# A change to a kernel

A Trainium2 kernel in raw Bass. Each change is traced through the code before it is run; then its result is given, and at the end why.

## The inputs

From the reference program:

~~~python
kernel_name = 'mk_decoder_postln_d1_seqx_r4_542f23'
~~~

The reference program's inputs, by name, type and shape:

~~~text
x: float32 [8, 512, 256]
ctx_1024: float32 [8, 512, 256]
L0_attn_Wqkv: float32 [256, 768]
L0_attn_Wout: float32 [256, 256]
L0_xattn_w_q: float32 [256, 256]
L0_xattn_b_q: float32 [256]
L0_xattn_w_k: float32 [256, 256]
L0_xattn_b_k: float32 [256]
L0_xattn_w_v: float32 [256, 256]
L0_xattn_b_v: float32 [256]
L0_xattn_w_o: float32 [256, 256]
L0_xattn_b_o: float32 [256]
L0_ffn_gate_w: float32 [8, 256]
L0_ffn_we_gate: float32 [8, 256, 256]
L0_ffn_we_up: float32 [8, 256, 256]
L0_ffn_we_down: float32 [8, 256, 256]
L0_ffn_ws_gate: float32 [512, 256]
L0_ffn_ws_up: float32 [512, 256]
L0_ffn_ws_down: float32 [256, 512]
~~~

## The kernel

This version passes the check below. Parts that the changes do not touch are left out, as marked.

~~~python
import concourse.bass as bass
from concourse import mybir
from contextlib import ExitStack
from dataclasses import dataclass, field
import numpy as np
F32 = mybir.dt.float32
F32R = mybir.dt.float32r
ALU = mybir.AluOpType
ACT = mybir.ActivationFunctionType
AX = mybir.AxisListType
P = 128
B, T, D = 8, 512, 256
H, HD = 16, 16
TT = T // P
FC = D // P
HG = 4
NG = H // HG
HM = H // FC
NSC, RING = 3, 4
SKIP_AT, SKIP = 13, 2
LEAD = 7
PV_AT = 2
NM_AT = 1
JOB_AT = 3
STEPS = NG * TT
NMAX = H * TT
EPS = 1e-5
SIDE = 64
NPROD = 3 * HD
HI, LO = 0, 1
SLOTS = 4
WCOL = {n: i * D for i, n in enumerate(("q", "k", "v", "w0", "cq", "ck", "cv", "w1"))}
NW = len(WCOL) * D
FIRST, SECOND = 0, 1
SELF, CROSS = 0, 1
LAG = 2
# ... lines 37 to 51 stand in the diff
    0: [("qf", 0, 1), ("k", 0, 1)], 1: [("nm0", 1, 0)], 2: [("kf", 0, 1), ("q", 1, 1)], 3: [("k", 1, 1)], 4: [("qf", 1, 1)],
    5: [("nm0", 2, 0), ("kf", 1, 1), ("v", 0, 1)], 9: [("nm0", 3, 0)], 10: [("v", 1, 1)], 11: [("x", 0, 2)], 13: [("nm0", 0, 1)],
    15: [("q", 0, 2)],
}
# ... lines 56 to 86 stand in the diff
SPLIT = ("q", "k", "ck", "cq", "xt", "nt0", "nt1", "nm0", "nm1", "x", "c")
def exists(b):
    return not isinstance(b, int) or 0 <= b < B
def shifted(table, k):
    return {s: [(kind, n, k + off) for kind, n, off in table[s] if exists(k + off)] for s in table}
@dataclass
class Half:
    name: str
    table: dict
    before: object
    cur: tuple = None
    nxt: tuple = None
    prv: tuple = None
    older: tuple = None
    tail: tuple = None
    k: object = None
    loads: dict = field(default_factory=dict)
    own: dict = field(default_factory=dict)
    cross: dict = field(default_factory=dict)
    stacks: dict = field(default_factory=dict)
    result: dict = field(default_factory=dict)
    clear: object = None
    def behind(self, s):
        if s:
            return [(*t, self.slots) for t in self.table.get(s - 1, [])]
        return [(*t, self.before.slots) for t in self.before.table.get(STEPS - 1, [])] if self.before else []
    def maxima(self, s):
        if s >= STEPS - LEAD:
            inst, first = self.nxt, TT * (s - (STEPS - LEAD))
        else:
            inst, first = self.cur, TT * (s + LEAD)
        return [(inst, n) for n in range(first, first + TT)] if inst and first < NMAX else []
    def ring_users(self):
        users = []
        for s in range(STEPS):
            turn = self.maxima(s)
            if self.name == "second" and s == SKIP_AT:
                users += [None] * SKIP
            for j in range(HG):
                if turn:
                    users.append(("max", *turn[j]))
                users += [t for t in self.table.get(s, []) if is_job(t[0]) and j == job_at(t[0])]
        return users
    def owners(self):
        last = self.before.owners() if self.before else [None] * RING
        for i, user in enumerate(self.ring_users(), self.base):
            last[i % RING] = user or last[i % RING]
        return last
    @property
    def base(self):
        if self.name in ("first", "second") or not self.before:
            return 0
        return (self.before.base + len(self.before.ring_users())) % RING
    @property
    def slots(self):
        return {u[0:2] if u[0] != "max" else ("max", u[1][0], u[2]): i % RING
                for i, u in enumerate(self.ring_users(), self.base) if u}
def is_job(kind):
    return kind in PER and kind not in ("x", "c")
def job_at(kind):
    return NM_AT if kind in ("nm0", "nm1") else JOB_AT
BANK_AT = {(SELF, 0): 1, (SELF, 1): 2, (CROSS, B - 2): 2, (CROSS, B - 1): 0}
def score_bank(inst, n):
    at = inst[0] if not isinstance(inst[1], int) else BANK_AT.get(inst, inst[0])
    return (n + at) % NSC
def previous(inst):
    a, b = inst
    if a == SELF:
        before = (CROSS, b - 3) if exists(b - 3) else (SELF, b - 1)
    else:
        before = (SELF, b + LAG) if exists(b + LAG) else (CROSS, b - 1)
    return alive(before)
def values_room(inst):
    return 2 if isinstance(inst[1], int) and inst in ((SELF, 1), (CROSS, B - 2)) else inst[0]
def alive(inst):
    return inst if exists(inst[1]) else None
def stacks_of(cur, nxt, prv):
    return {0: (cur, prv, 3), 4: (nxt, cur, 0), 8: (nxt, cur, 1), 12: (nxt, cur, 2)}
def first(k, before=None):
    cur, nxt, prv = alive((SELF, k)), alive((CROSS, k - 2)), alive((CROSS, k - 3))
    return Half("first", shifted(TASKS[FIRST], k), before, cur, nxt, prv, alive((SELF, k - 1)), prv,
                k=k, loads={2: [("x", k + 1), ("xin", k)]}, cross={1: (k - 2, 0), 6: (k - 2, 1)},
                stacks=stacks_of(cur, nxt, prv), result={14: k - 3}, clear=k)
def second(k, before=None):
    cur, nxt, prv = alive((CROSS, k - 2)), alive((SELF, k + 1)), alive((SELF, k))
    return Half("second", shifted(TASKS[SECOND], k), before, cur, nxt, prv, alive((CROSS, k - 3)), prv,
                k=k, loads={2: [("c", k - 1)]}, own={3: (k + 1, 0), 7: (k + 1, 1)}, stacks=stacks_of(cur, nxt, prv))
def before_loop():
# ... lines 175 to 179 left out
    s0, s1, s2, c0 = (SELF, 0), (SELF, 1), (SELF, 2), (CROSS, 0)
# ... lines 181 to 189 left out
def behind_loop():
    s7, c4, c5, c6, c7 = (SELF, B - 1), (CROSS, B - 4), (CROSS, B - 3), (CROSS, B - 2), (CROSS, B - 1)
    seventh = first(B - 1, second(B - 2))
    seventh.table = {**seventh.table, **shifted(S7, B - 1)}
# ... lines 194 to 203 left out
def upto_x1b(b):
    return b * (TT + 1) + TT
# ... lines 206 to 209 left out
def attention_phase(nc, x, xT, cT, w_att, tables, b_cols, bo_rows, x2, hbm_self, hbm_cross, slots_x, sums):
    with ExitStack() as ctx:
# ... lines 212 to 228 left out
        res = sb("res", [P, TT, D])
        rot = res[:, :, :].rearrange("p (a u) d -> p a (u d)", a=2)
# ... lines 231 to 238 left out
        x1 = sb("x1", [P, TT, D])
        x1b = sb("x1b", [P, TT, D])
        x1c = sb("x1c", [P, TT, D])
        st6 = sb("st6", [P, TT, 6])
        mv = sb("mv", [P, TT, 2])
        rstd = sb("rstd", [P, TT, 1])
# ... lines 245 to 253 left out
        w_hi, w_ready, consts = sem("w_hi"), sem("w_ready"), sem("consts")
        consts_dma = sem("consts_dma")
        in_sem = {n: sem(f"{n}_in") for n in ("x", "c", "xin")}
        job_done = {k: sem(f"{k}_done") for k in PER if k not in ("x", "c")}
        read = {k: sem(f"{k}_read") for k in job_done}
# ... lines 259 to 268 left out
        rden_done, stat_done, mv_done, var_done, rstd_done, ln_done = (
            [sem(f"{n}{a}") for a in range(2)] for n in ("rden", "stat", "mv", "var", "rstd", "ln"))
        x1b_done, x2_out, cleared = sem("x1b_done"), sem("x2_out"), sem("cleared")
# ... lines 272 to 282 left out
        def wait_done(eng, s, kind, b, n):
            if exists(b):
                eng.wait_ge(s, upto(kind, b, n))
# ... lines 286 to 293 left out
        def _(sp):
            for a in (SELF, CROSS):
# ... lines 296 to 316 left out
                for r, (qp, kp) in enumerate(((HI, HI), (HI, LO), (LO, HI))):
                    for s, part in ((0, qp), (1, kp)):
                        src = (hbm_cross if a else hbm_self)[m, rows, 2 * s + part, :]
                        for par in range(2):
                            row = SIDE * par + HD * r
                            sp.dma_start(qk[row:row + HD, s, 2 * g:2 * g + 2, :].bitcast(F32),
                                         src.rearrange("(h y d) t -> y d h t", y=2, d=HD)[par]).then_inc(stack_in[a][g], 16)
            def stacked(a, b, m):
                if isinstance(b, int) and b:
                    for g in (2 * m, 2 * m + 1):
                        sp.wait_ge(stack_in[a][g], b * 192)
            spare_rows = [rows[B * T:, :].rearrange("(k p a) d -> k p a d", k=B, p=SPARE_P) for rows in (sums, x2)]
            shares = slots_x.rearrange("g p t d -> (g p t) d").rearrange("(k p a) d -> k p a d", k=B, p=P)
            def load(name, b):
                if name == "x":
                    if exists(b - 3):
                        wait_alone(sp, lo_done["c"], upto("c", b - 3, 0), consts_dma, 48)
                    elif b:
                        sp.wait_ge(lo_done["x"], upto("x", b - 1, 0))
                    sp.dma_start(raw[:, :, :], xT[b, :, :, :]).then_inc(in_sem["x"], 16)
                elif name == "c":
                    if exists(b + LAG):
                        wait_alone(sp, lo_done["x"], upto("x", b + LAG, 0), consts_dma, 48)
                    else:
                        sp.wait_ge(lo_done["c"], upto("c", b - 1, 0))
                    sp.dma_start(raw[:, :, :], cT[b, :, :, :]).then_inc(in_sem["c"], 16)
                else:
                    if exists(b - 1):
                        wait_alone(sp, read["w0"], upto("w0", b - 1, 1), consts_dma, 48)
                    sp.dma_start(xin[:, :, :], x[b, :, :, :]).then_inc(in_sem["xin"], 16)
            def half(h):
                if h.name == "second" and isinstance(h.k, int) and h.k == -1:
                    sp.wait_ge(consts, 6)
                    sp.wait_ge(w_hi, 1)
                    sp.wait_ge(w_ready, 1)
                for s in range(STEPS):
                    if s in h.cross and exists(h.cross[s][0]):
                        b, m = h.cross[s]
                        stacked(CROSS, b, m)
                        sp.wait_ge(lo_done["cq"], upto("cq", b, m))
                        sp.wait_ge(lo_done["ck"], upto("ck", b, m))
                        sp.dma_start(hbm_cross[m], stage[:, m, :, :].bitcast(F32)).then_inc(cross_out[m], 16)
                    for kind, n, b in h.table.get(s, []):
                        if kind in ("nm0", "nm1"):
                            mrows(int(kind[2]), b, n)
                    if s in h.own and exists(h.own[s][0]):
                        b, m = h.own[s]
                        stacked(SELF, b, m)
                        sp.wait_ge(lo_done["k"], upto("k", b, m))
                        sp.dma_start(hbm_self[m], stage[:, m, :, :].bitcast(F32)).then_inc(self_out[m], 16)
                    for name, b in h.loads.get(s, []):
                        if exists(b):
                            load(name, b)
                    if s == 10 and h.clear is not None:
                        sp.dma_start(shares[h.clear, :, :, :], zeros[:, :].unsqueeze(1).to_broadcast([P, CLEAR, ROW])) \
                            .then_inc(cleared, 16)
                        for rows in spare_rows:
                            sp.dma_start(rows[h.clear, :, :, :],
                                         zeros[0:SPARE_P, 0:D].unsqueeze(1).to_broadcast([SPARE_P, SPARE_A, D])) \
                                .then_inc(cleared, 16)
                    if s in h.result and exists(h.result[s]):
                        b = h.result[s]
                        wait_alone(sp, ln_done[CROSS], b * TT + TT, consts_dma, 48)
                        sp.dma_start(x2_rows[b, :, :, :], res[:, :, :]).then_inc(x2_out, 16)
                    if s in h.stacks and h.stacks[s][0]:
                        stack(*h.stacks[s])
            every_period(sp, half)
            sp.wait_ge(x2_out, B * 16)
            sp.wait_ge(cleared, 3 * B * 16)
        @block.gpsimd
        def _(pool):
            nc.gpsimd.memset(ident[:, :], 0.0).then_inc(consts, 1)
            pool.wait_ge(consts, 1)
            nc.gpsimd.affine_select(out=ident[:, :], in_=ident[:, :], compare_op=ALU.not_equal, fill=1.0,
                                    base=0, pattern=[[-1, P]], channel_multiplier=1).then_inc(consts, 1)
            nc.gpsimd.memset(mhalf[:, :, :], -0.5).then_inc(consts, 1)
            nc.gpsimd.memset(eps[:, :, :], EPS).then_inc(consts, 1)
            nc.gpsimd.memset(one[:, :], 1.0).then_inc(consts, 1)
# ... lines 395 to 400 stand in the diff
                nc.gpsimd.tensor_tensor(out, value, high.bitcast(F32), ALU.subtract).then_inc(lo_done[kind], 1)
            def half(h):
                for s in range(STEPS):
                    for kind, n, b in h.table.get(s, []):
                        if kind in ("q", "k"):
                            c = 0 if kind == "q" else 1
                            pool.wait_ge(read[kind], upto(kind, b, n))
                            nc.gpsimd.tensor_tensor(rot[:, c, :], rot[:, c, :], trig[:, 1, :], ALU.mult) \
                                .then_inc(sin_done[kind], 1)
                            pool.wait_ge(sin_done[kind], upto(kind, b, n))
                            nc.gpsimd.tensor_tensor(cosq[:, c, :], cosq[:, c, :], rot[:, c, :], ALU.add) \
                                .then_inc(roped[kind], 1)
                        if kind in ("qf", "kf"):
                            c = 0 if kind == "qf" else 1
                            split_lo(kind[0], b, n, stage[:, n, 2 * c + LO, :], cosq[:, c, :], stage[:, n, 2 * c, :])
                        if kind == "x":
                            split_lo("x", b, 0, xf[:, LO, :, :], raw[:, :, :], xf[:, HI, :, :])
                        if kind == "c":
                            split_lo("c", b, 0, cf[:, LO, :, :], raw[:, :, :], cf[:, HI, :, :])
                        if kind in ("w0", "w1"):
                            a, at = int(kind[1]), slice(2 * n, 2 * n + 2)
                            pool.wait_ge(mv_done[a], b * TT + 2 * n + 2)
                            nc.gpsimd.tensor_tensor(rstd[:, at, :], mv[:, at, 1:2], eps[:, at, :], ALU.add) \
                                .then_inc(var_done[a], 1)
                            pool.wait_ge(var_done[a], upto(kind, b, n))
                            nc.gpsimd.tensor_tensor(rstd[:, at, :], rstd[:, at, :], mhalf[:, at, :], ALU.pow) \
                                .then_inc(rstd_done[a], 1)
                        if kind == "x1b" and exists(b - 1):
                            wait_done(pool, read["w1"], "w1", b - 2, 1)
                            wait_alone(pool, x1b_done, upto_x1b(b - 1), consts, 6)
                            nc.gpsimd.tensor_tensor(x1c[:, :, :].rearrange("p t d -> p (t d)"), x1b[:, :, :].rearrange("p t d -> p (t d)"),
                                                    zeros[:, 0:1].to_broadcast([P, TT * D]), ALU.add).then_inc(x1b_done, 1)
                        if kind == "x1b" and exists(b):
                            pool.wait_ge(ln_done[SELF], b * TT + TT)
                            if exists(b - 1):
                                wait_alone(pool, x1b_done, upto_x1b(b - 1) + 1, consts, 6)
                            for t in range(TT):
                                nc.gpsimd.tensor_tensor(x1b[:, t, :], x1[:, t, :], bo[:, :], ALU.add) \
                                    .then_inc(x1b_done, 1)
            every_period(pool, half)
        @block.scalar
        def _(act):
            act.wait_ge(consts, 5)
            nc.scalar.activation(qk[96:P, 1, :, :].rearrange("p h t -> p (h t)"), one[96:P, :].to_broadcast([P - 96, H // 2 * T]),
                                 ACT.Copy).then_inc(w_hi, 1)
            for a in (SELF, CROSS):
                act.wait_ge(raw_w[a], 16)
                nc.scalar.activation(w[:, HI, :, columns(a)], staged_w(a), ACT.Copy).then_inc(w_hi, 1)
            act.wait_ge(consts_dma, 48)
            def split_hi(kind, b, n, out, value, bias=None):
                if kind in job_done and kind not in ("q", "k"):
                    act.wait_ge(job_done[kind], upto(kind, b, n))
                if bias is None:
                    ins = nc.scalar.activation(out, value, ACT.Copy)
                else:
                    ins = nc.scalar.activation(out, value, ACT.Identity, bias=bias)
                ins.then_inc(hi_done[kind], 1)
            def mrow_wait(inst, g):
                a, b = inst
                act.wait_ge(mrow_in[a][g % 2], b * 128 + (g // 2) * 64 + 64)
            def head_outputs(inst, before, g):
                a, b = inst
                act.wait_ge(pv_done[a], b * STEPS + TT * g + TT)
                if before:
                    act.wait_ge(job_done[f"ot{before[0]}"], before[1] * TT + TT)
                nc.scalar.activation(ot[:, g, :], ps_out[:, :], ACT.Copy).then_inc(oev_done[a], 1)
            def stage_free(b, n):
                if exists(b + LAG):
                    act.wait_ge(self_out[n], (b + LAG) * 16 + 16)
                else:
                    act.wait_ge(cross_out[n], b * 16)
            def room_free(inst):
                before = previous(inst)
                if before:
                    act.wait_ge(job_done[f"w{before[0]}"], upto(f"w{before[0]}", before[1], 1))
            def task(kind, n, b, slot):
                if kind in ("qf", "kf"):
                    act.wait_ge(roped[kind[0]], upto(kind[0], b, n))
                    if exists(b - 3):
# ... lines 480 to 484 left out
                if kind in ("v", "cv"):
                    a = SELF if kind == "v" else CROSS
                    room = values_room((a, b))
                    held = b - 2 if isinstance(b, int) and room != 2 and values_room((a, b - 1)) == 2 else b - 1
                    if exists(held) and room != 2:
                        act.wait_ge(pv_done[a], held * STEPS + STEPS)
                    act.wait_ge(job_done[kind], upto(kind, b, n))
# ... lines 492 to 494 left out
                if kind == "x":
                    act.wait_ge(in_sem["x"], b * 16 + 16)
                    wait_done(act, job_done["v"], "v", b - 1, 1)
                    split_hi("x", b, 0, xf[:, HI, :, :], raw[:, :, :])
                if kind == "c":
                    act.wait_ge(in_sem["c"], b * 16 + 16)
                    wait_done(act, job_done["cv"], "cv", b - 1, 1)
                    split_hi("c", b, 0, cf[:, HI, :, :], raw[:, :, :])
                if kind == "ck":
                    stage_free(b, n)
                    split_hi(kind, b, n, stage[:, n, 2, :], bank(slot), bcol[:, 1, n:n + 1])
                if kind == "cq":
                    stage_free(b, n)
                    split_hi(kind, b, n, stage[:, n, 0, :], bank(slot), bcol[:, 0, n:n + 1])
                if kind == "nt1":
                    room_free((CROSS, b))
                    split_hi(kind, b, n, nf[:, HI, n, :], bank(slot), bcol[:, 2, n:n + 1])
                if kind == "nt0":
                    room_free((SELF, b))
                    split_hi(kind, b, n, nf[:, HI, n, :], bank(slot))
                if kind == "xt":
                    wait_done(act, job_done["cq"], "cq", b - 1, 1)
# ... lines 517 to 525 left out
            def half(h):
                if h.name == "own0":
                    act.wait_ge(w_ready, 5)
                for s in range(STEPS):
                    for kind, n, b, slots in h.behind(s):
                        if kind not in ("nm0", "nm1"):
                            task(kind, n, b, slots.get((kind, n)))
                    for j in range(HG):
                        if j == NM_AT + 1:
                            for kind, n, b in h.table.get(s, []):
                                if kind in ("nm0", "nm1"):
# ... lines 537 to 540 left out
                            if j == 0:
                                if s >= 2:
                                    act.wait_ge(pv_done[a], b * STEPS + s - 1)
                                elif h.prv:
                                    act.wait_ge(pv_done[h.prv[0]], h.prv[1] * STEPS + STEPS - 1 + s)
                            nc.scalar.activation(prob[:, s % 2, j, :], ps_sc[:, score_bank(h.cur, HG * s + j), :],
                                                 ACT.Exp, scale=HD ** -0.5).then_inc(exp_done[a], 1)
                    if s == 0 and h.tail:
                        head_outputs(h.tail, h.older, NG - 1)
                    if h.cur and s % TT == 0 and s:
                        head_outputs(h.cur, h.prv, s // TT - 1)
            every_period(act, half)
        @block.vector
        def _(dve):
            nc.vector.memset(qk[32:SIDE, 1, :, :].bitcast(F32), 1.0).then_inc(w_ready, 1)
            for a in (SELF, CROSS):
                dve.wait_ge(w_hi, 2 + a)
                nc.vector.tensor_tensor(w[:, LO, :, columns(a)], staged_w(a), w[:, HI, :, columns(a)].bitcast(F32),
                                        ALU.subtract).then_inc(w_ready, 1)
                nc.vector.memset(va[:, a, :, :, HD:2 * HD], 1.0).then_inc(w_ready, 1)
            dve.wait_ge(consts_dma, 48)
            def split_lo(kind, b, n, out, high, value, bias=None):
                dve.wait_ge(hi_done[kind], upto(kind, b, n))
                if bias is None:
                    ins = nc.vector.tensor_tensor(out, value, high.bitcast(F32), ALU.subtract)
                else:
                    ins = nc.vector.scalar_tensor_tensor(out=out, in0=value, scalar=bias, in1=high.bitcast(F32),
                                                         op0=ALU.add, op1=ALU.subtract)
                ins.then_inc(read[kind], 1)
            def maximum(inst, before, n, slot):
                (a, b), g = inst, n // (HG * TT)
                par, pair, c = place_of(n)
                r = 2 * TT * par + TT * (pair % 2) + c
                dve.wait_ge(smax_done[a], b * NMAX + n + 1)
                if n % (HG * TT) == 0:
                    if g >= 2:
                        dve.wait_ge(job_done[f"nm{a}"], upto(f"nm{a}", b, g - 2))
                    elif before:
                        dve.wait_ge(job_done[f"nm{before[0]}"], upto(f"nm{before[0]}", before[1], g + 2))
                nc.vector.tensor_reduce(nm[:, g % 2, r:r + 1], bank(slot), axis=AX.X, op=ALU.max,
                                        negate=True).then_inc(max_done[a], 1)
            def task(kind, n, b, slot):
                if kind in ("q", "k"):
                    c = 0 if kind == "q" else 1
                    if n:
                        dve.wait_ge(lo_done[kind], upto(kind, b, n - 1))
                    elif exists(b - 1):
                        dve.wait_ge(lo_done[kind], upto(kind, b - 1, 1))
                    if n == 0 and exists(b - 4):
                        dve.wait_ge(x2_out, (b - 4) * 16 + 16)
                    if n == 0 and exists(b - 3):
                        dve.wait_ge(ln_done[SELF], (b - 2) * TT + TT)
                    dve.wait_ge(job_done[kind], upto(kind, b, n))
                    nc.vector.tensor_tensor(cosq[:, c, :], bank(slot), trig[:, 0, :], ALU.mult)
                    nc.vector.stream_shuffle(rot[:, c, :], bank(slot), [p ^ 1 for p in range(32)]) \
                        .then_inc(read[kind], 1)
                if kind == "ck":
                    split_lo(kind, b, n, stage[:, n, 3, :], stage[:, n, 2, :], bank(slot), bcol[:, 1, n:n + 1])
                if kind == "cq":
                    split_lo(kind, b, n, stage[:, n, 1, :], stage[:, n, 0, :], bank(slot), bcol[:, 0, n:n + 1])
                if kind == "nt0":
                    split_lo(kind, b, n, nf[:, LO, n, :], nf[:, HI, n, :], bank(slot))
                if kind == "nt1":
                    split_lo(kind, b, n, nf[:, LO, n, :], nf[:, HI, n, :], bank(slot), bcol[:, 2, n:n + 1])
                if kind == "xt":
                    split_lo(kind, b, n, xg[:, LO, n, :], xg[:, HI, n, :], bank(slot))
                if kind in ("nm0", "nm1"):
                    split_lo(kind, b, n, mst[:, n % 2, LO, :], mst[:, n % 2, HI, :],
                             bank(slot)[0:HG * TT, 0:P])
                if kind in ("ot0", "ot1"):
                    a = int(kind[2])
                    heads = bank(slot).rearrange("p (h e) -> p h e", h=H)
                    if n == 0:
                        before = previous((a, b))
                        if before:
                            dve.wait_ge(job_done[f"nt{before[0]}"], upto(f"nt{before[0]}", before[1], 1))
                    dve.wait_ge(job_done[kind], upto(kind, b, n))
                    nc.vector.reciprocal(rden[:, n, :], heads[:, :, HD]).then_inc(rden_done[a], 1)
                    dve.wait_ge(rden_done[a], upto(kind, b, n))
# ... lines 620 to 625 stand in the diff
                        dve.wait_ge(in_sem["xin"], b * 16 + 16)
                        wait_done(dve, roped["k"], "k", b + 1 if exists(b - 1) else b + 2, 1)
                        if not exists(b + 1) and n == 0:
                            dve.wait_ge(x2_out, (b - 3) * 16 + 16)
                    else:
                        dve.wait_ge(x1b_done, upto_x1b(b) + 1)
                        if n == 0:
                            dve.wait_ge(ln_done[SELF], (b + LAG if exists(b + LAG) else B - 1) * TT + TT)
                        if n == 0 and not exists(b + LAG + 1):
                            dve.wait_ge(x2_out, (b - 1) * 16 + 16)
                    dve.wait_ge(job_done[kind], upto(kind, b, n))
                    nc.vector.tensor_tensor(res[:, at, :], bank(slot).rearrange("p (t n) -> p t n", t=2),
                                            (x1c if a else xin)[:, at, :], ALU.add).then_inc(read[kind], 1)
                    dve.wait_ge(read[kind], upto(kind, b, n))
                    for t in (2 * n, 2 * n + 1):
                        nc.vector.bn_stats(st6[:, t, :], res[:, t, :]).then_inc(stat_done[a], 1)
# ... lines 642 to 657 stand in the diff
                    turn = h.maxima(s)
                    for kind, n, b, of in h.behind(s):
                        if kind not in ("nm0", "nm1"):
                            task(kind, n, b, of.get((kind, n)))
                    for j in range(HG):
                        if j == NM_AT + 1:
                            for kind, n, b in h.table.get(s, []):
                                if kind in ("nm0", "nm1"):
                                    task(kind, n, b, slots[kind, n])
                        if turn:
                            inst, n = turn[j]
                            maximum(inst, h.prv if inst is h.cur else h.cur or h.prv, n, slots["max", inst[0], n])
            every_period(dve, half)
        @block.tensor
        def _(pe):
            pe.wait_ge(w_ready, 2)
            pe.wait_ge(consts, 6)
            pe.wait_ge(w_hi, 1)
            def products(out, pairs):
                parts = [(a, b) for a, b in ((HI, HI), (HI, LO), (LO, HI))]
                for n, (l, r) in enumerate(pairs):
                    for k, (a, b) in enumerate(parts):
                        ins = nc.tensor.matmul(out, l(a), r(b), start=(n == 0 and k == 0),
                                               stop=(n == len(pairs) - 1 and k == len(parts) - 1))
                return ins
            def free(user):
                if user and user[0] == "max":
                    (a, b), n = user[1:]
                    pe.wait_ge(max_done[a], b * NMAX + n + 1)
                elif user:
                    kind, n, b = user
                    pe.wait_ge(read[kind], upto(kind, b, n))
            def by_feature(kind, n, slot, src):
                c = WCOL[kind] + P * n
                return products(bank(slot), [(lambda a, f=f: w[:, a, f, c:c + P], lambda p, f=f: src[:, p, f, :])
                                                for f in range(FC)])
            def by_token(kind, n, slot, src):
                c = WCOL[kind]
                for part in range(2):
                    t = P * (2 * n + part)
                    ins = products(bank(slot)[:, D * part:D * part + D],
                                   [(lambda a, f=f: src[:, a, f, t:t + P], lambda p, f=f: w[:, p, f, c:c + D])
                                    for f in range(FC)])
                return ins
            def turn(n, slot, src):
                for t in range(TT):
                    ins = nc.tensor.transpose(bank(slot)[:, P * t:P * t + P], src[:, t, P * n:P * n + P], ident[:, :])
                return ins
            def job(kind, n, b, slot):
                if kind in ("q", "k", "v"):
                    pe.wait_ge(lo_done["x"], upto("x", b, 0))
                    ins = (by_token if kind == "v" else by_feature)(kind, n, slot, xf)
                elif kind in ("ck", "cv"):
                    pe.wait_ge(lo_done["c"], upto("c", b, 0))
                    ins = (by_token if kind == "cv" else by_feature)(kind, n, slot, cf)
                elif kind == "cq":
                    pe.wait_ge(lo_done["xt"], upto("xt", b, 1))
                    ins = by_feature(kind, n, slot, xg)
                elif kind in ("ot0", "ot1"):
                    pe.wait_ge(oev_done[int(kind[2])], b * NG + NG)
                    for g in range(NG):
                        ins = nc.tensor.transpose(bank(slot)[:, P * g:P * g + P], ot[:, g, P * n:P * n + P], ident[:, :])
                elif kind in ("nt0", "nt1"):
                    a = kind[2]
                    pe.wait_ge(read[f"ot{a}"], upto(f"ot{a}", b, TT - 1))
                    ins = turn(n, slot, on)
                elif kind in ("w0", "w1"):
                    a = kind[1]
                    pe.wait_ge(lo_done[f"nt{a}"], upto(f"nt{a}", b, 1))
                    ins = by_token(kind, n, slot, nf)
                elif kind == "xt":
                    pe.wait_ge(ln_done[SELF], b * TT + TT)
                    ins = turn(n, slot, x1)
                else:
                    a = int(kind[2])
                    pe.wait_ge(max_done[a], b * NMAX + (n + 1) * HG * TT)
                    ins = nc.tensor.transpose(bank(slot)[0:HG * TT, 0:P], nm[:, n % 2, :], ident[:, :])
                ins.then_inc(job_done[kind], 1)
# ... lines 736 to 756 left out
            def head_outputs(inst, before, s):
                (a, b), g, c = inst, s // TT, s % TT
                pe.wait_ge(exp_done[a], b * NMAX + HG * s + HG)
                if s == 0:
                    v = "cv" if a else "v"
# ... lines 762 to 772 left out
            def half(h):
                if h.name == "own0":
                    pe.wait_ge(w_ready, 5)
                if h.name == "own1":
                    pe.wait_ge(consts, 7)
# ... lines 778 to 804 left out
I = 256
# ... lines 806 to 833 left out
def moe_phase(nc, x2, slots_x, sums, w_moe, w_gate, index, numbers, out):
    with ExitStack() as ctx:
# ... lines 836 to 839 left out
        w1 = sb("we1", [P, 2, 3, FC, I], F32R)
# ... lines 841 to 844 left out
        before = sb("before", [P, P], BF16)
# ... lines 846 to 860 left out
        mv = sb("mv2", [P, 2, TT, 2])
        rstd = sb("rstd2", [P, 2, TT, 1])
# ... lines 863 to 876 left out
        with nc.sbuf_tensor("we", [P, 3, 2, 3, FC, I], F32R) as shared_room:
            w0, w2, w3 = (shared_room[:, k, :, :, :, :] for k in range(3))
        weights = (w0, w1[:, :, :, :, :], w2, w3)
# ... lines 880 to 889 left out
        w_hi, w_lo, consts, ready = sem("we_hi"), sem("we_lo"), sem("consts2"), sem("ready")
# ... lines 891 to 904 left out
        both_done, total_done, moments_done, rstd_done, norm_done = (
# ... lines 906 to 1018 left out
        def _(pool):
            nc.gpsimd.memset(ident[:, :], 0.0).then_inc(consts, 1)
            nc.gpsimd.memset(before[:, :], 1.0).then_inc(consts, 1)
            nc.gpsimd.memset(ones[:, :], 1.0).then_inc(consts, 1)
            nc.gpsimd.memset(mhalf[:, :, :], -0.5).then_inc(consts, 1)
            nc.gpsimd.memset(eps[:, :, :], EPS).then_inc(consts, 1)
            nc.gpsimd.memset(xin[:, :, :, D:ROW], 0.0).then_inc(consts, 1)
            nc.gpsimd.memset(mone[:, :, :], -1.0).then_inc(consts, 1)
            pool.wait_ge(consts, 7)
            nc.gpsimd.affine_select(out=ident[:, :], in_=ident[:, :], compare_op=ALU.not_equal, fill=1.0,
                                    base=0, pattern=[[-1, P]], channel_multiplier=1).then_inc(consts, 1)
            nc.gpsimd.affine_select(out=before[:, :], in_=before[:, :], compare_op=ALU.is_gt, fill=0.0,
                                    base=0, pattern=[[1, P]], channel_multiplier=-1).then_inc(consts, 1)
            pool.wait_ge(consts, 9)
# ... lines 1033 to 1041 left out
            def add(kk, j):
                g, c, e = chunk_of(kk, j), j % NCH, 2 * kk + j // NCH
                if c == 0 and is_chunk(g - 2 * NCH):
                    for n in range(NCH):
                        wait_alone(pool, added[n], 16 * CT * (e - 1), consts, 9)
                wait_alone(pool, picked, PICKS * (g + 1), consts, 9)
                wait_alone(pool, ym_done, out_of_chunk(g, CT - 1), consts, 9)
# ... lines 1049 to 1062 left out
            for n in range(B):
# ... lines 1064 to 1069 left out
                nc.gpsimd.tensor_tensor(shift[:, q, :, :], mv[:, q, :, 0:1], mone[:, :, :], ALU.mult).then_inc(rstd_done, 1)
                nc.gpsimd.tensor_tensor(rstd[:, q, :, :], mv[:, q, :, 1:2], eps[:, :, :], ALU.add).then_inc(rstd_done, 1)
                pool.wait_ge(rstd_done, 4 * n + 2)
                nc.gpsimd.tensor_tensor(rstd[:, q, :, :], rstd[:, q, :, :], mhalf[:, :, :], ALU.pow) \
                    .then_inc(rstd_done, 1)
                pool.wait_ge(rstd_done, 4 * n + 3)
                nc.gpsimd.tensor_tensor(shift[:, q, :, :], shift[:, q, :, :], rstd[:, q, :, :], ALU.mult) \
                    .then_inc(rstd_done, 1)
        @block.scalar
        def _(act):
# ... lines 1080 to 1119 left out
            act.wait_ge(consts, 9)
# ... lines 1121 to 1183 left out
            def norm(n):
                act.wait_ge(rstd_done, 4 * n + 4)
                for t in range(TT):
                    nc.scalar.activation(total(n)[:, t, :], total(n)[:, t, :], ACT.Identity, scale=rstd[:, n % 2, t, :],
# ... lines 1188 to 1202 left out
        def _(dve):
# ... lines 1204 to 1206 left out
            nc.vector.tensor_tensor(wg[:, LO, :, :], wgraw[:, :, :], wg[:, HI, :, :].bitcast(F32), ALU.subtract) \
                .then_inc(ready, 1)
            def split_lo(at, par, n):
                dve.wait_ge(w_hi, n + 2)
                nc.vector.tensor_tensor(weights[at][:, LO, :, :, :].rearrange("p a f i -> p (a f i)"),
                                        wraw[:, par, :, :, :].rearrange("p a f i -> p (a f i)"),
                                        weights[at][:, HI, :, :, :].rearrange("p a f i -> p (a f i)").bitcast(F32),
                                        ALU.subtract).then_inc(w_lo, 1)
            def x_lo(i, f):
                dve.wait_ge(xhi_done, i * FC + f + 1)
                nc.vector.tensor_tensor(xf[:, i, LO, f, :], ps_t[:, 0, :], xf[:, i, HI, f, :].bitcast(F32),
                                        ALU.subtract).then_inc(xlo_done, 1)
# ... lines 1219 to 1236 left out
            def choose(i):
# ... lines 1238 to 1241 left out
                v.tensor_tensor(shifted, logits, wide(mx), ALU.subtract).then_inc(shift_done, 1)
# ... lines 1243 to 1245 left out
                step(v.tensor_tensor(s, e, wide(inv), ALU.mult))
                step(v.tensor_reduce(top1, s, axis=AX.X, op=ALU.max))
                step(v.tensor_tensor(eq, s, wide(top1), ALU.is_equal))
                step(v.tensor_tensor(cand, eq, number, ALU.mult))
                step(v.tensor_reduce(j1, cand, axis=AX.X, op=ALU.min))
                step(v.tensor_tensor(one, number, wide(j1), ALU.is_equal))
                step(v.scalar_tensor_tensor(out=rest, in0=one, scalar=-2.0, in1=s, op0=ALU.mult, op1=ALU.add))
                step(v.tensor_reduce(top2, rest, axis=AX.X, op=ALU.max))
                step(v.tensor_tensor(eq, rest, wide(top2), ALU.is_equal))
                step(v.tensor_tensor(cand, eq, number, ALU.mult))
# ... lines 1256 to 1261 left out
                step(v.tensor_tensor(weight, s, wide(inv), ALU.mult))
# ... lines 1263 to 1268 left out
            def place(i):
                q, done = i % HELD, [CHOSEN + 1]
                step = make_step(i, done)
                step(v.tensor_scalar(past, pos, float(CAP), float(PLACES), ALU.is_ge, ALU.mult))
                step(v.tensor_tensor(pos, pos, first_place, ALU.add))
                step(v.tensor_tensor(pos, pos, past, ALU.add))
                step(v.tensor_tensor(prod[:, :, :, :].rearrange("p c t e -> p c (t e)"),
                                     choice[:, :, :, :].rearrange("p c t e -> p c (t e)"),
                                     pos.rearrange("p t e -> p (t e)").unsqueeze(1).to_broadcast([P, 2, TT * NE]),
                                     ALU.mult))
# ... lines 1279 to 1287 left out
            def product(j, c):
# ... lines 1289 to 1294 left out
                nc.vector.tensor_tensor(h[:, c, :], ps_gu[:, 2 * c + 1, :], sg[:, c, :], ALU.mult).then_inc(h_done, 1)
            def h_lo(j, c):
                dve.wait_ge(hhi_done, of_job(j, c))
                nc.vector.tensor_tensor(hf[:, j % 2, LO, c, :], h[:, c, :], hf[:, j % 2, HI, c, :].bitcast(F32),
                                        ALU.subtract).then_inc(hlo_done, 1)
# ... lines 1300 to 1319 left out
            def pick(g, c, e):
# ... lines 1321 to 1325 left out
                nc.vector.scalar_tensor_tensor(out=extra[:, :, :], in0=number_of, scalar=0.0, in1=spare[:, c, :, :],
                                               op0=ALU.is_equal, op1=ALU.mult).then_inc(picked, 1)
# ... lines 1328 to 1331 left out
            def chunk_lo(g, p):
                dve.wait_ge(xhi_done, TURNS + g + 1)
                x_part = xf[:, B - 2 + p, :, :, 0:CH]
                nc.vector.tensor_tensor(x_part[:, LO, :, :], ps_t[:, p, :].rearrange("p (f t) -> p f t", f=FC),
                                        x_part[:, HI, :, :].bitcast(F32), ALU.subtract).then_inc(xlo_done, 1)
            def chunk(kk, j):
# ... lines 1338 to 1344 left out
                nc.vector.tensor_tensor(h[:, p, :], ps_gu[:, 2 * p + 1, :], sg[:, p, :], ALU.mult).then_inc(h_done, 1)
                dve.wait_ge(hhi_done, of_chunk(g))
                nc.vector.tensor_tensor(hf[:, p, LO, :, 0:CH], h[:, p, :].rearrange("p (c t) -> p c t", c=IC),
                                        hf[:, p, HI, :, 0:CH].bitcast(F32), ALU.subtract).then_inc(hlo_done, 1)
# ... lines 1349 to 1355 left out
            def moments(n):
# ... lines 1357 to 1373 left out
                for t in range(TT):
                    dve.wait_ge(moments_done, 2 * TT * n + TT + t)
                    nc.vector.bn_aggr(mv[:, q, t, :], st6[:, q, t, :]).then_inc(moments_done, 1)
# ... lines 1377 to 1384 left out
        def _(pe):
            pe.wait_ge(consts, 9)
# ... lines 1387 to 1568 left out
~~~

## The check

Each version is built for the chip and then run in the instruction-level simulator with its race detector on. The run must end, and the outputs must be finite and agree with the reference within bounds. A version can fail by a data race, a semaphore race, a deadlock, NaN or inf, wrong values, a read of memory that it has not written, or a refusal by the build. The simulator fills memory that was never written with NaN and refuses most reads of bytes that still belong to an earlier tile.

## Change 1, to the kernel above

~~~diff
--- before.py
+++ after.py
@@ -37,15 +37,15 @@
 TASKS = {
     FIRST: {
         0: [("ck", 0, -2)], 1: [("nm0", 1, 0), ("ot1", 0, -3)], 2: [("ot1", 1, -3), ("cq", 1, -2)],
-        3: [("ot1", 2, -3), ("ck", 1, -2)], 4: [("ot1", 3, -3), ("cv", 0, -2)], 5: [("nm0", 2, 0), ("cv", 1, -2)], 7: [("nt1", 0, -3)],
-        8: [("nt1", 1, -3)], 9: [("nm0", 3, 0), ("w1", 0, -3)], 10: [("w1", 1, -3)], 11: [("x", 0, 1)],
-        12: [("ln1", 0, -3), ("xt", 0, -1)], 13: [("nm1", 0, -2), ("xt", 1, -1), ("x1b", 0, -1)], 15: [("q", 0, 1)],
+        3: [("ot1", 2, -3), ("ck", 1, -2)], 4: [("ot1", 3, -3), ("cv", 0, -2)], 5: [("nm0", 2, 0), ("cv", 1, -2)], 6: [("x", 0, 1)], 7: [("nt1", 0, -3)],
+        8: [("nt1", 1, -3)], 9: [("nm0", 3, 0), ("w1", 0, -3)], 10: [("w1", 1, -3)], 11: [("ln1", 0, -3)],
+        12: [("ln1", 1, -3), ("xt", 0, -1)], 13: [("nm1", 0, -2)], 14: [("xt", 1, -1)], 15: [("q", 0, 1)],
     },
     SECOND: {
         0: [("qf", 0, 1), ("k", 0, 1)], 1: [("nm1", 1, -2), ("ot0", 0, 0)], 2: [("kf", 0, 1), ("ot0", 1, 0), ("q", 1, 1)],
         3: [("ot0", 2, 0), ("k", 1, 1)], 4: [("qf", 1, 1), ("ot0", 3, 0)], 5: [("nm1", 2, -2), ("kf", 1, 1), ("v", 0, 1)],
-        6: [("nt0", 0, 0)], 7: [("nt0", 1, 0)], 8: [("w0", 0, 0)], 9: [("nm1", 3, -2), ("w0", 1, 0)], 10: [("v", 1, 1)],
-        11: [("ln0", 0, 0)], 12: [("c", 0, -1)], 13: [("nm0", 0, 1)], 15: [("cq", 0, -1)],
+        6: [("nt0", 0, 0), ("x1b", 0, -1)], 7: [("nt0", 1, 0)], 8: [("w0", 0, 0)], 9: [("nm1", 3, -2), ("w0", 1, 0)],
+        10: [("v", 1, 1), ("ln0", 0, 0)], 11: [("ln0", 1, 0)], 12: [("c", 0, -1)], 13: [("nm0", 0, 1)], 15: [("cq", 0, -1)],
     },
 }
 S0 = {
@@ -56,31 +56,32 @@
 S1 = {
     0: [("qf", 0, 2), ("k", 0, 2)], 1: [("nm0", 1, 1), ("ot0", 0, 0)], 2: [("kf", 0, 2), ("ot0", 1, 0), ("q", 1, 2)],
     3: [("ot0", 2, 0), ("k", 1, 2)], 4: [("qf", 1, 2), ("ot0", 3, 0)], 5: [("nm0", 2, 1), ("kf", 1, 2), ("v", 0, 2)],
-    6: [("nt0", 0, 0)], 7: [("nt0", 1, 0)], 8: [("w0", 0, 0)], 9: [("nm0", 3, 1), ("w0", 1, 0)], 10: [("v", 1, 2)],
-    11: [("ln0", 0, 0)], 12: [("c", 0, 0), ("xt", 0, 0)], 13: [("nm0", 0, 2), ("xt", 1, 0)], 14: [("x1b", 0, 0)], 15: [("cq", 0, 0)],
+    6: [("nt0", 0, 0)], 7: [("nt0", 1, 0)], 8: [("w0", 0, 0)], 9: [("nm0", 3, 1), ("w0", 1, 0)], 10: [("v", 1, 2), ("ln0", 0, 0)],
+    11: [("ln0", 1, 0)], 12: [("c", 0, 0), ("xt", 0, 0)], 13: [("nm0", 0, 2)], 14: [("xt", 1, 0)], 15: [("cq", 0, 0)],
 }
 S2 = {
     0: [("ck", 0, 0)], 1: [("nm0", 1, 2), ("ot0", 0, 1)], 2: [("ot0", 1, 1), ("cq", 1, 0)],
-    3: [("ot0", 2, 1), ("ck", 1, 0)], 4: [("ot0", 3, 1), ("cv", 0, 0)], 5: [("nm0", 2, 2), ("cv", 1, 0)], 6: [("nt0", 0, 1)],
-    7: [("nt0", 1, 1)], 8: [("w0", 0, 1)], 9: [("nm0", 3, 2), ("w0", 1, 1)], 11: [("ln0", 0, 1), ("x", 0, 3)],
-    12: [("xt", 0, 1)], 13: [("nm1", 0, 0), ("xt", 1, 1)], 14: [("x1b", 0, 1)], 15: [("q", 0, 3)],
+    3: [("ot0", 2, 1), ("ck", 1, 0)], 4: [("ot0", 3, 1), ("cv", 0, 0)], 5: [("nm0", 2, 2), ("cv", 1, 0)], 6: [("nt0", 0, 1), ("x1b", 0, 0)],
+    7: [("nt0", 1, 1)], 8: [("w0", 0, 1)], 9: [("nm0", 3, 2), ("w0", 1, 1)], 10: [("ln0", 0, 1)], 11: [("ln0", 1, 1), ("x", 0, 3)],
+    12: [("xt", 0, 1)], 13: [("nm1", 0, 0)], 14: [("xt", 1, 1)], 15: [("q", 0, 3)],
 }
-S7 = {11: [("c", 0, -1)], 15: [("cq", 0, -1)]}
+S7 = {11: [("ln1", 0, -3), ("c", 0, -1)], 15: [("cq", 0, -1)]}
 C5 = {
     0: [("ck", 0, 6)], 1: [("nm1", 1, 5), ("ot0", 0, 7)], 2: [("ot0", 1, 7), ("cq", 1, 6)],
-    3: [("ot0", 2, 7), ("ck", 1, 6)], 4: [("ot0", 3, 7), ("cv", 0, 6)], 5: [("nm1", 2, 5), ("cv", 1, 6)], 6: [("nt0", 0, 7)],
-    7: [("nt0", 1, 7)], 8: [("w0", 0, 7)], 9: [("nm1", 3, 5), ("w0", 1, 7)], 11: [("ln0", 0, 7), ("c", 0, 7)],
-    12: [("xt", 0, 7)], 13: [("nm1", 0, 6), ("xt", 1, 7)], 15: [("cq", 0, 7)],
+    3: [("ot0", 2, 7), ("ck", 1, 6)], 4: [("ot0", 3, 7), ("cv", 0, 6)], 5: [("nm1", 2, 5), ("cv", 1, 6)], 6: [("nt0", 0, 7), ("x1b", 0, 6)],
+    7: [("nt0", 1, 7)], 8: [("w0", 0, 7)], 9: [("nm1", 3, 5), ("w0", 1, 7)], 10: [("ln0", 0, 7)], 11: [("ln0", 1, 7), ("c", 0, 7)],
+    12: [("xt", 0, 7)], 13: [("nm1", 0, 6)], 14: [("xt", 1, 7)], 15: [("cq", 0, 7)],
 }
 C6 = {
     0: [("ck", 0, 7)], 1: [("nm1", 1, 6), ("ot1", 0, 5)], 2: [("ot1", 1, 5), ("cq", 1, 7)],
     3: [("ot1", 2, 5), ("ck", 1, 7)], 4: [("ot1", 3, 5), ("cv", 0, 7)], 5: [("nm1", 2, 6), ("cv", 1, 7)], 7: [("nt1", 0, 5)],
-    8: [("nt1", 1, 5)], 9: [("nm1", 3, 6), ("w1", 0, 5)], 10: [("w1", 1, 5)], 12: [("ln1", 0, 5)], 13: [("nm1", 0, 7), ("x1b", 0, 7)],
+    8: [("nt1", 1, 5)], 9: [("nm1", 3, 6), ("w1", 0, 5)], 10: [("w1", 1, 5)], 11: [("ln1", 0, 5)], 12: [("ln1", 1, 5)],
+    13: [("nm1", 0, 7)], 14: [("x1b", 0, 7)],
 }
 C7 = {
     1: [("nm1", 1, 7), ("ot1", 0, 6)], 2: [("ot1", 1, 6)], 3: [("ot1", 2, 6)], 4: [("ot1", 3, 6)], 5: [("nm1", 2, 7)],
-    7: [("nt1", 0, 6)], 8: [("nt1", 1, 6)], 9: [("nm1", 3, 7), ("w1", 0, 6)], 10: [("w1", 1, 6)], 12: [("ln1", 0, 6)],
-    13: [("x1b", 0, 8)],
+    7: [("nt1", 0, 6)], 8: [("nt1", 1, 6)], 9: [("nm1", 3, 7), ("w1", 0, 6)], 10: [("w1", 1, 6)], 11: [("ln1", 0, 6)], 12: [("ln1", 1, 6)],
+    14: [("x1b", 0, 8)],
 }
 PER = {"q": 2, "k": 2, "v": 2, "ck": 2, "cv": 2, "xt": 2, "cq": 2, "nt0": 2, "nt1": 2, "w0": 2, "w1": 2,
        "ot0": TT, "ot1": TT, "nm0": NG, "nm1": NG, "x": 1, "c": 1}
@@ -395,6 +396,7 @@
             nc.gpsimd.memset(zeros[:, :], 0.0).then_inc(consts, 1)
             pool.wait_ge(consts, 6)
             nc.gpsimd.memset(va[:, 2, :, :, HD:2 * HD], 1.0).then_inc(consts, 1)
+            pool.wait_ge(consts, 7)
             pool.wait_ge(consts_dma, 48)
             def split_lo(kind, b, n, out, value, high):
                 pool.wait_ge(hi_done[kind], upto(kind, b, n))
@@ -620,6 +622,8 @@
                     nc.vector.tensor_tensor(on[:, n, :].rearrange("p (h d) -> p h d", h=H), heads[:, :, 0:HD],
                                             rden[:, n, :].unsqueeze(2).to_broadcast([P, H, HD]), ALU.mult) \
                         .then_inc(read[kind], 1)
+                if kind in ("ln0", "ln1"):
+                    normalize(kind, n, b)
                 if kind in ("w0", "w1"):
                     a, at = int(kind[1]), slice(2 * n, 2 * n + 2)
                     if a == SELF:
@@ -642,16 +646,16 @@
                     for t in (2 * n, 2 * n + 1):
                         wait_alone(dve, stat_done[a], b * TT + t + 1, w_hi, 1)
                         nc.vector.bn_aggr(mv[:, t, :], st6[:, t, :]).then_inc(mv_done[a], 1)
-                if kind in ("ln0", "ln1"):
-                    a = int(kind[2])
-                    if a == SELF:
-                        wait_done(dve, job_done["xt"], "xt", b - 1, 1)
-                        if exists(b - 1):
-                            dve.wait_ge(x1b_done, upto_x1b(b - 1))
-                    for t in range(TT):
-                        dve.wait_ge(rstd_done[a], b * 2 + t // 2 + 1)
-                        nc.vector.tensor_scalar((res if a else x1)[:, t, :], res[:, t, :], mv[:, t, 0:1],
-                                                rstd[:, t, :], ALU.subtract, ALU.mult).then_inc(ln_done[a], 1)
+            def normalize(kind, n, b):
+                a = int(kind[2])
+                if a == SELF and n == 0:
+                    wait_done(dve, job_done["xt"], "xt", b - 1, 1)
+                    if exists(b - 1):
+                        dve.wait_ge(x1b_done, upto_x1b(b - 1))
+                dve.wait_ge(rstd_done[a], b * 2 + n + 1)
+                for t in (2 * n, 2 * n + 1):
+                    nc.vector.tensor_scalar((res if a else x1)[:, t, :], res[:, t, :], mv[:, t, 0:1],
+                                            rstd[:, t, :], ALU.subtract, ALU.mult).then_inc(ln_done[a], 1)
             def half(h):
                 slots = h.slots
                 for s in range(STEPS):
~~~

### Trace

1. Hunks in order.
 - TASKS FIRST: `x` moves from step 11 to 6; `ln1` splits into n=0 at 11 and n=1 at 12; `xt` 1 moves from 13 to 14; `x1b` leaves this half.
 - TASKS SECOND: `x1b` (offset -1) arrives at 6; `ln0` becomes two items at 10 and 11.
 - S1, S2, C5: the same kind of moves. S7 gains `ln1` 0 at 11. C6 and C7 split `ln1` and put `x1b` at 14.
 - Pool: one more `pool.wait_ge(consts, 7)`.
 - Vector: `ln` code becomes `normalize(kind, n, b)`, two tiles a call, called from `task`.
 - Touched: `x1`, `x1b`, `x1c`, `res`, `xf`, `xg`, ring slots, `ln_done`, `rstd_done`, `x1b_done`.

2. Which halves carry each `x1b`? S2 has b=0. `second(2)` to `second(6)` have offset -1, so b=1..5. C5 has 6, C6 has 7, C7 has 8. Every b from 0 to 8 appears once, provided C5 takes the place of `second(7)`. The chain is in omitted lines, but C5's ot0 7 matches that place. Counts: b=0 gives four increments, `upto_x1b(0)` = 4. b=1 copies (5), then four (9) = `upto_x1b(1)`. b=8 copies only, to 8*5 = 40, which is `upto_x1b(7)+1` = 39+1. The constants hold.

3. Does `x1c` arrive in time for `w1`? In `first(k)`, `w1` for k-3 waits `x1b_done` at `upto_x1b(b) + 1`, the copy made inside `x1b` k-2, now in `second(k-1)` step 6. For k=3: `w1` 0 needs 5, given in `second(2)`. For k=7: `w1` 4 needs 25, given by `x1b` 5 in `second(6)`. C6: `w1` 5 needs 30, given in C5. C7: `w1` 6 needs 35, given at C6 step 14. All lie in an earlier half. In reverse, the copy overwrites `x1c` after `wait_done(pool, read["w1"], "w1", b - 2, 1)`. In `second(k)` that is `w1` k-3, issued in `first(k)`. For C7 it is `w1` 6 at step 10 against `x1b` at 14. No cycle appears.

4. Can `ln0` overwrite `x1` before its readers finish? In `second(k)`, Vector reaches `ln0` 0 at step 11 through `behind`. It waits for `xt` k-1 part 1, issued by PE in `first(k)` step 14, and for `upto_x1b(k-1)`, made by Pool at step 6 of the same half. Pool's earlier items are ropes and low parts for q and k, which depend on steps up to 5. The `x1b` itself waits `ln_done[SELF]` for k-1, completed in the previous second half. In S2: `ln0` 1 waits 4, from `x1b` 0 at step 6, which needs S1's `ln0` pair. The n=1 call skips these waits, but Vector has one in-order queue, so it issues after the n=0 call has passed them. Its tiles 2 and 3 are thus covered.

5. Are the `ln` counts right? Each call increments twice; n=0 and n=1 make `TT`=4. For b=0, waits are `rstd_done` 1 and 2; for b=7, 15 and 16. Pool increments `rstd_done` once per w item, n=0 then 1. The old loop used `b * 2 + t // 2 + 1`, which gives the same values for t=0..3. Pool's increment follows `mv_done` at `b * TT + 2 * n + 2`, so reading `mv[:, t, 0:1]` as a pointer scalar is ordered behind `bn_aggr` through a semaphore. The Vector page warns that program order alone would not do that; here there is a wait. `res` was waited for by `read[kind]` before `bn_stats`. Name and operands are sound: `normalize` is defined before `every_period(dve, half)` calls anything.

6. Can an `ln` half be lost? S7 overwrites dictionary key 11 of `first(7)`: hence its new `ln1` 0, offset -3, b=4. Key 12 is not overridden and keeps `ln1` 1. C6 and C7 hold both halves for 5 and 6. `ln1` for 7 lies behind C7, in omitted lines 194 to 203. A table shifted from FIRST would give both halves; nothing printed tells. This stays open and is not counted as a fault.

7. `res` also holds `rot`. In `first(k)`, Vector runs `w1` at 10 and 11, `ln1` at 12 and 13. SP at 14 waits `ln_done[CROSS]` at `b * TT + TT` and stores. q for k+1, at step 0 of the next half on Vector, waits `x2_out` for (k+1)-4 = k-3. That is the very store. In S2 to `second(2)`, q 3 waits only `ln_done[SELF]` 8, both halves of `ln0` 1. For C5, `w0` 7 waits `x2_out` for 4.

8. Earlier `x`: does it overwrite `xf` while it is read? Act handles item 6 at step 7 of `first(k)`, b=k+1, and waits `job_done["v"]` for k part 1. That job sits at `second(k-1)` step 10. q and k of batch k precede it on PE, and the PE page says matmuls complete in program order. Pool writes the low part after `hi_done`. `raw` is loaded at SP step 2 after `lo_done["c"]` for k-2, from `second(k-1)` step 12. In `first(3)`: x 4 waits c 1, issued in `second(2)`. At k=7 the item is b=8 and `exists` drops it. The next c load waits `lo_done["x"]` for k+1.

9. Does Pool's wait at step 6 close a loop? It needs Act at step 7. Act up to there needs PE's scores and head outputs, the `nm0` jobs, SP's `mrow_in` copies and `self_out` stores, the cq, ck, cv jobs and `ot` transposes, plus roped values only in earlier halves. Pool's next item, `w1` at 9, comes later than all of these. No loop.

10. `xt` 1 at 14. Jobs enter the ring at `JOB_AT` 3, so step 14 gives max, max, max, max, xt; step 15 gives four maxima, then q or cq. The fourth maximum of step 15 takes the slot of xt, and `free` waits `read["xt"]`. Vector reads it at the head of step 15, before its own maxima, after Act's high part at the head of the same step. S1 and C5 have cq at 15, needing `lo_done["xt"]` part 1; that is fed by the same heads. The number of jobs per half is unchanged, and `slots` and `owners` both derive from `ring_users`, so the writer and readers shift together. S1's xt 0 at 12 needs `ln0` 1, executed at the head of Vector step 12, which itself needs only Pool's step 9 item.

11. Pool's wait on 7: six increments precede, the `va` memset is the seventh, so it is reachable. `wait_alone` is in omitted lines; its arguments `consts, 6` stay satisfied.

12. Weighing: no fault was found in the printed lines. The riskiest new access is `x1b` k-1 reading `x1` in the half in which `ln0` k rewrites it; `dve.wait_ge(x1b_done, upto_x1b(b - 1))` closes it. The residual doubt is the unseen tail with `ln1` 7: a missing half there would leave `ln_done[CROSS]` at 30 and hang SP. The forecast is a pass.

Verdict before the run: it passes the check (chance of passing: 85 in 100).

### Result

The version passed the check. It also gave the right result on a Trainium2 chip.

## Why change 1 passed

A near version deadlocked:

~~~text
DeadlockException: Deadlock detected!
simulate(): machine quiescent with 52 timeline(s) still parked — deadlock:
  core 0 I-10371: parked on SemWait { wait: SyncWait { sync_type: semaphore, id: 185, ant_name: Some("mrow_in11"), wait_mode: sem_ge_imm, wait_value: Some(704), wait_reg: None }, receive_overhead_ns: 29 }
  core 0 I-1402: parked on SemWait { wait: SyncWait { sync_type: semaphore, id: 190, ant_name: Some("mv0"), wait_mode: sem_ge_imm, wait_value: Some(30), wait_reg: None }, receive_overhead_ns: 35 }
~~~

From that version to this one:

~~~diff
--- before.py
+++ after.py
@@ -66,5 +66,5 @@
     12: [("xt", 0, 1)], 13: [("nm1", 0, 0)], 14: [("xt", 1, 1)], 15: [("q", 0, 3)],
 }
-S7 = {11: [("c", 0, -1)], 15: [("cq", 0, -1)]}
+S7 = {11: [("ln1", 0, -3), ("c", 0, -1)], 15: [("cq", 0, -1)]}
 C5 = {
     0: [("ck", 0, 6)], 1: [("nm1", 1, 5), ("ot0", 0, 7)], 2: [("ot0", 1, 7), ("cq", 1, 6)],
~~~

The easiest place to break is the merge `{**seventh.table, **shifted(S7, B - 1)}`: a key in S7 replaces the whole entry of `first(7)`. Before the change, key 11 held only `("x", 0, 1)`, and x 8 does not exist, so replacing it lost nothing. Now `FIRST` puts `("ln1", 0, -3)` there. `S7 = {11: [("ln1", 0, -3), ("c", 0, -1)], ...` keeps it for batch 4.

The near version lacks that item. `normalize` adds two to `ln_done` per call, so `ln_done[CROSS]` stands at 16 + 2 = 18. At step 14, SP waits for `b * TT + TT` = 20 before it stores `res`, and stops there.

The two printed waits fit, though the links to them are likely, since the message names no setter. `mrow_in11` at 704 is CROSS batch 5, group 1 (5 * 128 + 64). Its item `("nm1", 1, 5)` stands in C5, behind SP's stop. `mv0` at 30 is batch 7, n = 0 (28 + 2). Vector's w0 7 needs the job that PE issues at step 8 of C5, behind the wait of its scores for `mrow_in11` at 704 at step 4.

The deciding rule comes from the code: the merge replaces by key, and each batch needs both `ln1` items.

The other moves hold through their waits. `ln0` waits for `xt` and `x1b` of the batch before, and q waits for `ln_done[SELF]` from batch 3 on and also for `x2_out` from batch 4 on.

The trace in hindsight. Step 6 decided it: it saw that key 11 is replaced and that the new `ln1` 0 restores batch 4. It did not follow a missing item to SP's wait for 20; step 12 made that count for batch 7 instead, 30 against 32, correctly.

One step has false words. Step 7: q 3 "waits only `ln_done[SELF]` 8"; it also waits for `lo_done["q"]` and `job_done["q"]`.

Steps 2, 6 and 11 touched omitted lines: the chain of halves, the tail that holds `ln1` 7, and `wait_alone`. The passing run settles for this program that no half of `ln1` 7 is lost. It also settles that Pool's wait at step 6 closes no cycle.

To carry over. When a task is moved or split in a table that a special table overrides key by key, check every overridden key for items it now drops, and compare the semaphore count left with the next wait on it.
